# A change to a kernel

A Trainium2 kernel in Tile. Each change is traced through the code before it is run; then its result is given, and at the end why.

## The reference

~~~python
import numpy as np
import jax
import jax.numpy as jnp
def _softmax(x, axis=-1):
    return jax.nn.softmax(x, axis=axis)
def _gelu(x):
    return jax.nn.gelu(x, approximate=True)
def _silu(x):
    return jax.nn.silu(x)
def _sigmoid(x):
    return jax.nn.sigmoid(x)
def _layernorm(x, axis=-1, eps=1e-05):
    m = jnp.mean(x, axis=axis, keepdims=True)
    v = jnp.var(x, axis=axis, keepdims=True)
    return (x - m) / jnp.sqrt(v + eps)
def _scatter_add(tgt, idx, src, axis=0):
    return tgt.at[idx].add(src)
def _segment_sum(src, seg, n):
    return jax.ops.segment_sum(src, seg, n)
kernel_name = 'mk_macaron_d1_jaxref_r8_032874'
def setup_inputs(seed: int=0):
    np.random.seed(seed)
    _w = jnp.asarray
    def _L0_attn_setup():
        import jax, jax.numpy as jnp
        import numpy as np
        BATCH, SEQ, D_MODEL, N_HEADS, D_HEAD = (2, 256, 256, 16, 128)
        ATTN_SCALE = np.sqrt(D_HEAD).astype(np.float32)
        IGNORE = jnp.float32(-100000.0)
        key = jax.random.key(seed)
        ks = jax.random.split(key, 5)
        init = 1.0 / np.sqrt(D_MODEL)
        return {'x': jax.random.normal(ks[0], (BATCH, SEQ, D_MODEL), jnp.float32), 'W_Q': jax.random.normal(ks[1], (N_HEADS, D_MODEL, D_HEAD), jnp.float32) * init, 'W_K': jax.random.normal(ks[2], (N_HEADS, D_MODEL, D_HEAD), jnp.float32) * init, 'W_V': jax.random.normal(ks[3], (N_HEADS, D_MODEL, D_HEAD), jnp.float32) * init, 'W_O': jax.random.normal(ks[4], (N_HEADS, D_HEAD, D_MODEL), jnp.float32) * init, 'b_Q': jnp.zeros((N_HEADS, D_HEAD), jnp.float32), 'b_K': jnp.zeros((N_HEADS, D_HEAD), jnp.float32), 'b_V': jnp.zeros((N_HEADS, D_HEAD), jnp.float32), 'b_O': jnp.zeros((D_MODEL,), jnp.float32)}
    _L0_attn_in = _L0_attn_setup()
    def _L0_ffn_setup():
        import jax, jax.numpy as jnp
        import numpy as np
        H = 256
        E = 8
        TOP_K = 2
        I_MOE = 176
        I_SH = 704
        BS, NT = (2, 64)
        key = jax.random.key(seed)
        ks = jax.random.split(key, 7)
        s = lambda d: (1.0 / np.sqrt(d)).astype(np.float32)
        return {'hidden_states': jax.random.normal(ks[0], (BS, NT, H), jnp.float32), 'gate_w': jax.random.normal(ks[1], (E, H), jnp.float32) * s(H), 'w1': jax.random.normal(ks[2], (E, 2 * I_MOE, H), jnp.float32) * s(H), 'w2': jax.random.normal(ks[3], (E, H, I_MOE), jnp.float32) * s(I_MOE), 'shared_gate_up_w': jax.random.normal(ks[4], (2 * I_SH, H), jnp.float32) * s(H), 'shared_down_w': jax.random.normal(ks[5], (H, I_SH), jnp.float32) * s(I_SH), 'shared_gate_w': jax.random.normal(ks[6], (1, H), jnp.float32) * s(H)}
    _L0_ffn_in = _L0_ffn_setup()
    _d = {'L0_attn_x': _L0_attn_in['x'], 'L0_attn_W_Q': _L0_attn_in['W_Q'], 'L0_attn_W_K': _L0_attn_in['W_K'], 'L0_attn_W_V': _L0_attn_in['W_V'], 'L0_attn_W_O': _L0_attn_in['W_O'], 'L0_attn_b_Q': _L0_attn_in['b_Q'], 'L0_attn_b_K': _L0_attn_in['b_K'], 'L0_attn_b_V': _L0_attn_in['b_V'], 'L0_attn_b_O': _L0_attn_in['b_O'], 'L0_ffn_gate_w': _L0_ffn_in['gate_w'], 'L0_ffn_w1': _L0_ffn_in['w1'], 'L0_ffn_w2': _L0_ffn_in['w2'], 'L0_ffn_shared_gate_up_w': _L0_ffn_in['shared_gate_up_w'], 'L0_ffn_shared_down_w': _L0_ffn_in['shared_down_w'], 'L0_ffn_shared_gate_w': _L0_ffn_in['shared_gate_w']}
    _x0 = _d['L0_attn_x']
    _d['L0_attn_x'] = jax.random.normal(jax.random.fold_in(jax.random.key(seed), 1), (4, 256, 256), dtype=_x0.dtype)
    del _x0
    return _d
def reference(L0_attn_x, L0_attn_W_Q, L0_attn_W_K, L0_attn_W_V, L0_attn_W_O, L0_attn_b_Q, L0_attn_b_K, L0_attn_b_V, L0_attn_b_O, L0_ffn_gate_w, L0_ffn_w1, L0_ffn_w2, L0_ffn_shared_gate_up_w, L0_ffn_shared_down_w, L0_ffn_shared_gate_w):
    def _L0_attn_ref(x, W_Q, W_K, W_V, W_O, b_Q, b_K, b_V, b_O):
        import jax, jax.numpy as jnp
        import numpy as np
        BATCH, SEQ, D_MODEL, N_HEADS, D_HEAD = (2, 256, 256, 16, 128)
        ATTN_SCALE = np.sqrt(D_HEAD).astype(np.float32)
        IGNORE = jnp.float32(-100000.0)
        q = jnp.einsum('bpd,hde->bphe', x, W_Q) + b_Q
        k = jnp.einsum('bpd,hde->bphe', x, W_K) + b_K
        v = jnp.einsum('bpd,hde->bphe', x, W_V) + b_V
        scores = jnp.einsum('bqhe,bkhe->bhqk', q, k) / ATTN_SCALE
        S = x.shape[1]
        causal = jnp.tril(jnp.ones((S, S), bool))
        scores = jnp.where(causal, scores, IGNORE)
        attn = jax.nn.softmax(scores, axis=-1)
        z = jnp.einsum('bkhe,bhqk->bqhe', v, attn)
        out = jnp.einsum('bqhe,hed->bqd', z, W_O) + b_O
        return out
    def _L0_ffn_ref(hidden_states, gate_w, w1, w2, shared_gate_up_w, shared_down_w, shared_gate_w):
        import jax, jax.numpy as jnp
        import numpy as np
        H = 256
        E = 8
        TOP_K = 2
        I_MOE = 176
        I_SH = 704
        BS, NT = (2, 64)
        bs, nt, h = hidden_states.shape
        x = hidden_states.reshape(-1, h)
        T = x.shape[0]
        gu = x @ shared_gate_up_w.T
        g, u = jnp.split(gu, 2, axis=-1)
        shared = jax.nn.silu(g) * u @ shared_down_w.T
        shared = jax.nn.sigmoid(x @ shared_gate_w.T) * shared
        logits = x @ gate_w.T
        probs = jax.nn.softmax(logits.astype(jnp.float32), axis=-1)
        top_w, top_i = jax.lax.top_k(probs, TOP_K)
        top_w = top_w / jnp.sum(top_w, axis=-1, keepdims=True)
        combine = jnp.zeros((T, E), top_w.dtype).at[jnp.arange(T)[:, None], top_i].set(top_w)
        gu_e = jnp.einsum('th,eih->tei', x, w1)
        ge, ue = jnp.split(gu_e, 2, axis=-1)
        he = jax.nn.silu(ge) * ue
        ye = jnp.einsum('tei,ehi->teh', he, w2)
        out = jnp.einsum('teh,te->th', ye, combine.astype(x.dtype)) + shared
        return out.reshape(bs, nt, h)
    x = L0_attn_x
    x = x + 0.5 * _L0_ffn_ref(_layernorm(x, axis=-1), L0_ffn_gate_w, L0_ffn_w1, L0_ffn_w2, L0_ffn_shared_gate_up_w, L0_ffn_shared_down_w, L0_ffn_shared_gate_w)
    x = x + _L0_attn_ref(_layernorm(x, axis=-1), L0_attn_W_Q, L0_attn_W_K, L0_attn_W_V, L0_attn_W_O, L0_attn_b_Q, L0_attn_b_K, L0_attn_b_V, L0_attn_b_O)
    x = x + 0.5 * _L0_ffn_ref(_layernorm(x, axis=-1), L0_ffn_gate_w, L0_ffn_w1, L0_ffn_w2, L0_ffn_shared_gate_up_w, L0_ffn_shared_down_w, L0_ffn_shared_gate_w)
    return x
_drawn_inputs = setup_inputs
def setup_inputs(seed=0):
    import zlib
    import numpy as np
    out = dict(_drawn_inputs(seed))
    spreads = {'L0_attn_b_Q': (0.0, 0.1),
     'L0_attn_b_K': (0.0, 0.1),
     'L0_attn_b_V': (0.0, 0.1),
     'L0_attn_b_O': (0.0, 0.1)}
    factors = {}
    for name, (base, spread) in spreads.items():
        noise = np.random.default_rng([zlib.crc32(name.encode()), seed]).standard_normal(out[name].shape)
        drawn = base * np.exp(spread * noise) if base else spread * noise
        out[name] = jnp.asarray(drawn.astype(out[name].dtype))
    for name, factor in factors.items():
        out[name] = (out[name] * factor).astype(out[name].dtype)
    return out
~~~

## The kernel

This version passes the check below.

~~~python
import math
from contextlib import ExitStack
import concourse.bass as bass
import concourse.tile as tile
from concourse import mybir
from concourse.masks import make_identity
from concourse._compat import with_exitstack
F32 = mybir.dt.float32
F32R = mybir.dt.float32r
BF16 = mybir.dt.bfloat16
I32 = mybir.dt.int32
AF = mybir.ActivationFunctionType
ALU = mybir.AluOpType
AX = mybir.AxisListType
P = 128
B, S, D = 4, 256, 256
H, DH = 16, 128
E, IM, ISH = 8, 176, 704
NT = B * S // P
TPB = 4
NB = NT // TPB
TB = TPB * P
DC = D // P
GU = 2 * IM
REST = IM - P
HALF = 64
NSC = ISH // P
GH = 2
NG = H // GH
SLOT_TILES = 2 * NT + E - 1
NEG = -1.0e30
LN_EPS = 1e-5
SCALE = 1.0 / math.sqrt(DH)
CONSTS = {
    "ident": P, "before": P, "iota": P, "mask": 3 * P, "rank": NT * E, "thr": E * NT,
    "edge": SLOT_TILES + 1, "tok": 2 * NT,
}
@with_exitstack
def tile_macaron(
    ctx: ExitStack,
    tc: tile.TileContext,
    x,
    w_route,
    w_gu,
    w_down,
    w_sgu,
    w_sdown,
    w_heads,
    b_qkv,
    b_o,
    consts,
    out,
):
    nc = tc.nc
    const = ctx.enter_context(tc.tile_pool(name="const", bufs=1))
    work = ctx.enter_context(tc.tile_pool(name="work", bufs=2))
    small = ctx.enter_context(tc.tile_pool(name="small", bufs=1))
    psum = ctx.enter_context(tc.tile_pool(name="psum", bufs=2, space=bass.MemoryType.PSUM))
    dram = ctx.enter_context(tc.tile_pool(name="dram", bufs=1, space=bass.MemoryType.DRAM))
    def ps_a(name):
        return psum.tile([P, 512], F32, tag="a", name=name, bufs=4)
    def ps_b(name):
        return psum.tile([P, 512], F32, tag="b", name=name)
    def ps_c(name):
        return psum.tile([P, 512], F32, tag="c", name=name)
    normed = dram.tile([B * S, D], F32, name="normed")
    results = dram.tile([SLOT_TILES * P, D], F32, name="results")
    def keep(name, shape, dtype=F32):
        return const.tile(list(shape), dtype, tag=name, name=name)
    def carve(area, start, shape, dtype=None):
        size = math.prod(shape)
        if dtype == BF16:
            size //= 2
        v = area[:, start : start + size]
        if dtype is not None:
            v = v.bitcast(dtype)
        if len(shape) == 2:
            v = v.rearrange("p (a b) -> p a b", b=shape[1])
        elif len(shape) == 3:
            v = v.rearrange("p (a b c) -> p a b c", b=shape[1], c=shape[2])
        return v
    W = DC * GH * DH
    m = {}
    def area(name, phase, size, dtype):
        return work.tile([P, size], dtype, tag=name, name=f"{name}_{phase}", bufs=1)
    def area_a(phase):
        t = area("area_a", phase, E * DC * GU, F32R)
        if phase != 2:
            m["w1lo"] = t.rearrange("p (e i) -> p e i", e=E)
            m["w1lo_flat"] = t
            return
        m["wqk0"] = [[carve(t, (q * 2 + i) * W, [DC, GH * DH]) for i in range(2)] for q in range(2)]
        m["wo"] = [carve(t, (4 + i) * W, [GH, D]) for i in range(2)]
        m["wv"] = [carve(t, (6 + i) * W, [DC, GH * DH]) for i in range(2)]
        m["z"] = [[carve(t, 8 * W + i * TB, [TB]) for i in range(2)]]
    def area_b(phase):
        t1 = area("area_b1", phase, 6 * TB, F32R)
        t2 = area("area_b2", phase, 5 * TB, F32 if phase == 2 else F32R)
        if phase != 2:
            m["hid"] = [carve((t1, t2)[i // 6], i % 6 * TB, [TB]) for i in range(11)]
            return
        m["wqk1"] = [[carve(t1, (q * 2 + i) * W, [DC, GH * DH]) for i in range(2)] for q in range(2)]
        m["z"].append([carve(t1, 4 * W + i * TB, [TB]) for i in range(2)])
        m["v"] = [carve(t2, 2 * b * TB, [TPB, GH * DH]) for b in range(2)]
        m["aT"] = [carve(t2, 4 * TB, [3 * P])]
    def area_c(phase):
        t1 = area("area_c1", phase, 2688, F32 if phase == 2 else F32R)
        t2 = area("area_c2", phase, 1536, F32)
        if phase == 2:
            m["q"] = [carve(t1, b * TB, [TB]) for b in range(2)]
            m["k"] = [carve(t1, (2 + b) * TB, [TB]) for b in range(2)]
            m["aT"].append(carve(t1, 4 * TB, [3 * P]))
            m["s"] = [carve(t2, b * 3 * P, [3, P]) for b in range(4)]
            return
        m["xgT"] = [[carve(t1, (b * 2 + i) * D, [DC, P]) for i in range(2)] for b in range(3)]
        m["hT"] = [carve(t1, 1536 + b * 384, [2, P]) for b in range(3)]
        m["hL"] = [carve(t1, 1536 + b * 384 + 256, [P]) for b in range(3)]
        m["xg"] = [carve(t2, b * D, [D]) for b in range(4)]
        m["y"] = [carve(t2, 1024 + b * D, [D]) for b in range(2)]
        J = SLOT_TILES
        m["past"] = carve(t2, 0, [2 * NT, J + 1])
        m["here"] = carve(t2, 2 * NT * (J + 1), [2, 2 * NT, J], BF16)
        m["at"] = carve(t2, 1024, [2, NT, E])
    xt = [keep(f"x{blk}", [P, TPB, D]) for blk in range(NB)]
    def load_x(blk, t0, t1):
        rows = slice((blk * TPB + t0) * P, (blk * TPB + t1) * P)
        nc.sync.dma_start(xt[blk][:, t0:t1, :], x[rows, :].rearrange("(t p) d -> p t d", p=P))
    cst = keep("cst", [P, sum(CONSTS.values())])
    part, at = {}, 0
    for name, size in CONSTS.items():
        part[name] = cst[:, at : at + size]
        at += size
    ident = part["ident"]
    mask = part["mask"].rearrange("p (b k) -> p b k", k=P)
    rank = part["rank"].rearrange("p (t e) -> p t e", e=E)
    thr = part["thr"].rearrange("p (e j) -> p e j", e=E)
    tok = part["tok"].rearrange("p (i t) -> p i t", i=2)
    def split(raw, hi, lo, lo_eng=None):
        nc.scalar.copy(hi, raw)
        (lo_eng or nc.vector).tensor_tensor(lo, raw, hi, ALU.subtract)
    def staged(name, shape, src, queue):
        t = work.tile(shape, F32, tag="stage", name=name, bufs=3)
        queue.dma_start(t, src)
        return t
    half = keep("half", [P, TPB])
    nc.gpsimd.memset(half, -0.5)
    wr = [keep(f"wr{i}", [P, DC, P], F32R) for i in range(2)]
    for i in range(2):
        nc.gpsimd.memset(wr[i].bitcast(F32), 0.0)
    def router_weights():
        raw = staged("wr_raw", [P, DC, E + 1], w_route, nc.sync)
        split(raw, wr[0][:, :, : E + 1], wr[1][:, :, : E + 1])
    wsgu = [keep(f"wsgu{i}", [P, 11, DC, P], F32R) for i in range(2)]
    def sgu_weights(c):
        n = slice(c, min(c + 2, 11))
        raw = staged(f"sgu{c}", [P, n.stop - n.start, DC, P], w_sgu[:, n], nc.sync)
        split(raw, wsgu[0][:, n], wsgu[1][:, n])
    wsdown = [keep(f"wsdown{i}", [P, NSC + 1, D], F32R) for i in range(2)]
    def sdown_weights(c):
        n = slice(c, c + 2)
        raw = staged(f"sdown{c}", [P, 2, D], w_sdown[:, n], nc.sync)
        split(raw, wsdown[0][:, n], wsdown[1][:, n])
    one8 = keep("one8", [P, E])
    nc.gpsimd.memset(one8, 1.0)
    ones = keep("ones", [P, P], BF16)
    nc.gpsimd.memset(ones, 1.0)
    hid = [keep(f"hid{i}", [P, 2 * P]) for i in range(2)]
    for t in hid:
        nc.gpsimd.memset(t[:, P:], 0.0)
    w1hi = keep("w1hi", [P, E, DC * GU], F32R)
    w2 = [keep(f"w2{i}", [P, E, 2, D], F32R) for i in range(2)]
    before = keep("before", [P, P], BF16)
    def gu_weights(n, e, lo_eng):
        raw = staged(f"w1_{n}_{e}", [P, DC * GU], w_gu[:, e, :], nc.sync)
        if n == 1:
            nc.scalar.copy(w1hi[:, e], raw)
        lo_eng.tensor_tensor(m["w1lo"][:, e], raw, w1hi[:, e], ALU.subtract)
    def down_weights(e, lo_eng):
        raw = staged(f"w2_{e}", [P, 2, D], w_down[e], nc.sync)
        split(raw, w2[0][:, e], w2[1][:, e], lo_eng)
    def passes(ps, ws, xs, start, stop):
        for i, (a, b) in enumerate(((0, 0), (0, 1), (1, 0))):
            nc.tensor.matmul(ps, ws[a], xs[b], start=start and i == 0, stop=stop and i == 2)
    xT = [[keep(f"xT{blk}{i}", [P, DC, TB], F32R) for i in range(2)] for blk in range(NB)]
    xn = {}
    mvs, rss = {}, {}
    def stats(blk, n, tt):
        nm = f"{n}_{blk}"
        if tt == 0:
            mvs[blk] = small.tile([P, TPB, 2], F32, tag="mv", name=f"mv_{nm}", bufs=2)
        st = small.tile([P, 6], F32, tag="st", name=f"st_{nm}_{tt}", bufs=4)
        nc.vector.bn_stats(st, xt[blk][:, tt, :])
        return lambda: nc.vector.bn_aggr(mvs[blk][:, tt, :], st)
    def root(blk, n):
        rss[blk] = rs = small.tile([P, TPB], F32, tag="rs", name=f"rs_{n}_{blk}", bufs=2)
        nc.vector.tensor_scalar(rs, mvs[blk][:, :, 1], LN_EPS, None, ALU.add)
        nc.gpsimd.tensor_tensor(rs, rs, half, ALU.pow)
    def measure(blk, n):
        for f in [stats(blk, n, tt) for tt in range(TPB)]:
            f()
        root(blk, n)
    def norm(blk, n):
        xn[n, blk] = t = work.tile([P, TPB, D], F32, tag="xn", name=f"xn_{n}_{blk}", bufs=1)
        for tt in range(TPB):
            nc.vector.tensor_scalar(
                t[:, tt, :], xt[blk][:, tt, :], mvs[blk][:, tt, 0:1], rss[blk][:, tt : tt + 1],
                ALU.subtract, ALU.mult,
            )
        if n != 2:
            nc.sync.dma_start(
                normed[blk * TB : (blk + 1) * TB, :].rearrange("(t p) d -> p t d", p=P), t
            )
    def turn(blk, n):
        pts = [ps_b(f"lnp_{n}_{blk}_{dc}") for dc in range(DC)]
        for dc in range(DC):
            for tt in range(TPB):
                nc.tensor.transpose(
                    pts[dc][:, tt * P : (tt + 1) * P], xn[n, blk][:, tt, dc * P : (dc + 1) * P], ident
                )
            nc.scalar.copy(xT[blk][0][:, dc, :], pts[dc])
            nc.vector.tensor_tensor(xT[blk][1][:, dc, :], pts[dc], xT[blk][0][:, dc, :], ALU.subtract)
    lg = {}
    lT = {}
    def stat(n, name, shape=(P, NT), dt=F32):
        return small.tile(list(shape), dt, tag=name, name=f"{name}_{n}")
    def logits(blk, n):
        pl = ps_b(f"pl_{n}_{blk}")
        for dc in range(DC):
            passes(pl, [w[:, dc, :] for w in wr], [t[:, dc, :] for t in xT[blk]], dc == 0, dc == DC - 1)
        lT[blk] = work.tile([P, TB], F32, tag="h", name=f"lT_{n}_{blk}")
        nc.vector.tensor_copy(lT[blk][: E + 1, :], pl[: E + 1, :])
    def logits_turn(blk, n):
        if blk == 0:
            lg[n] = stat(n, "lg", (P, NT, E + 1))
        pt = ps_b(f"plt_{n}_{blk}")
        for tt in range(TPB):
            nc.tensor.transpose(
                pt[:, tt * 16 : tt * 16 + E + 1], lT[blk][: E + 1, tt * P : (tt + 1) * P],
                ident[: E + 1, : E + 1],
            )
        nc.vector.tensor_copy(
            lg[n][:, blk * TPB : (blk + 1) * TPB, :],
            pt[:, : TPB * 16].rearrange("p (t e) -> p t e", e=16)[:, :, : E + 1],
        )
    def route(n):
        lo = lg[n][:, :, :E]
        oh = stat(n, "oh", (P, 2, NT, E))
        gates = stat(n, "gates", (P, 3, NT))
        def spread(t):
            return t.unsqueeze(2).to_broadcast([P, NT, E])
        def first_max(src, k, oh_k):
            m = stat(n, f"m{k}")
            nc.vector.tensor_reduce(m, src, AX.X, ALU.max)
            eq = stat(n, "eq", (P, NT, E))
            nc.vector.tensor_tensor(eq, src, spread(m), ALU.is_equal)
            nc.vector.tensor_mul(eq, eq, rank)
            r = stat(n, "r")
            nc.vector.tensor_reduce(r, eq, AX.X, ALU.max)
            nc.vector.tensor_tensor(oh_k, eq, spread(r), ALU.is_equal)
            return m
        m1 = first_max(lo, 1, oh[:, 0])
        rest = stat(n, "rest", (P, NT, E))
        nc.vector.scalar_tensor_tensor(rest, oh[:, 0], -3.0e38, lo, ALU.mult, ALU.add)
        m2 = first_max(rest, 2, oh[:, 1])
        both = stat(n, "both", (P, NT + 1, E), BF16)
        nc.vector.memset(both[:, NT, :], 0.0)
        nc.vector.tensor_tensor(both[:, :NT, :], oh[:, 0], oh[:, 1], ALU.add)
        nc.vector.tensor_sub(gates[:, 0, :], m1, m2)
        nc.vector.tensor_sub(gates[:, 1, :], m2, m1)
        nc.vector.tensor_copy(gates[:, 2, :], lg[n][:, :, E])
        nc.scalar.activation(gates, gates, AF.Tanh, scale=0.5)
        nc.vector.tensor_scalar(gates, gates, 0.25, 0.25, ALU.mult, ALU.add)
        yield gates, None, None
        pr = ps_b(f"pr_{n}")
        nc.tensor.matmul(
            pr[:, : (NT + 1) * E], before, both.rearrange("p t e -> p (t e)"), start=True, stop=False
        )
        for t in range(NT):
            nc.tensor.matmul(
                pr[:, (t + 1) * E : (NT + 1) * E].rearrange("p (t e) -> p t e", e=E),
                ones,
                both[:, t : t + 1, :].to_broadcast([P, NT - t, E]),
                start=False,
                stop=t == NT - 1,
            )
        rk = stat(n, "rk", (P, NT + 1, E))
        nc.vector.tensor_copy(rk, pr[:, : (NT + 1) * E].rearrange("p (t e) -> p t e", e=E))
        more = stat(n, "more", (P, E, NT))
        nc.vector.tensor_tensor(
            more, rk[:, NT, :].unsqueeze(2).to_broadcast([P, E, NT]), thr, ALU.is_gt
        )
        nt_e = stat(n, "nt_e", (P, E))
        nc.vector.tensor_reduce(nt_e, more, AX.X, ALU.add)
        end = stat(n, "end", (P, E))
        nc.vector.tensor_tensor_scan(end, one8, nt_e, 0.0, ALU.mult, ALU.add)
        first = stat(n, "first", (P, E))
        nc.vector.tensor_sub(first, end, nt_e)
        nc.vector.scalar_tensor_tensor(
            rk[:, :NT, :], first.unsqueeze(1).to_broadcast([P, NT, E]), float(P), rk[:, :NT, :],
            ALU.mult, ALU.add,
        )
        atk = m["at"]
        nc.vector.tensor_tensor(
            atk, oh, rk[:, :NT, :].unsqueeze(1).to_broadcast([P, 2, NT, E]), ALU.mult
        )
        slot = stat(n, "slot", (P, 2 * NT))
        nc.vector.tensor_reduce(slot, atk.rearrange("p k t e -> p (k t) e"), AX.X, ALU.add)
        J = SLOT_TILES
        past = m["past"]
        nc.vector.tensor_tensor(
            past,
            slot.unsqueeze(2).to_broadcast([P, 2 * NT, J + 1]),
            part["edge"].unsqueeze(1).to_broadcast([P, 2 * NT, J + 1]),
            ALU.is_ge,
        )
        tiles = stat(n, "tiles", (P, 2 * NT))
        nc.vector.tensor_reduce(tiles, past, AX.X, ALU.add)
        place = stat(n, "place", (P, 2 * NT))
        nc.vector.scalar_tensor_tensor(place, tiles, -float(P), slot, ALU.mult, ALU.add)
        nc.vector.tensor_scalar(place, place, float(P), None, ALU.add)
        yield gates, None, None
        nc.vector.tensor_tensor(past[:, :, :J], past[:, :, :J], past[:, :, 1:], ALU.subtract)
        here = m["here"]
        for i in range(2):
            for k in range(2):
                ts = slice(k * NT, (k + 1) * NT)
                nc.vector.tensor_tensor(
                    here[:, i, ts, :], past[:, ts, :J],
                    tok[:, i, :].unsqueeze(2).to_broadcast([P, NT, J]), ALU.mult,
                )
        lanes = work.tile([P, 2 * NT, P], BF16, tag="xn", name=f"lanes_{n}", bufs=1)
        for k in range(2):
            ts = slice(k * NT, (k + 1) * NT)
            nc.vector.tensor_tensor(
                lanes[:, ts, :],
                place[:, ts].unsqueeze(2).to_broadcast([P, NT, P]),
                part["iota"].unsqueeze(1).to_broadcast([P, NT, P]),
                ALU.is_equal,
            )
        yield gates, None, None
        pi = ps_b(f"pi_{n}")
        for t in range(2 * NT):
            nc.tensor.matmul(
                pi[:, : 2 * J].rearrange("p (i j) -> p i j", i=2),
                lanes[:, t, :], here[:, :, t, :], start=t == 0, stop=t == 2 * NT - 1,
            )
        token = stat(n, "token", (P, J), I32)
        with nc.allow_low_precision("whole numbers below 1024"):
            nc.vector.tensor_reduce(
                token, pi[:, : 2 * J].rearrange("p (i j) -> p j i", i=2), AX.X, ALU.add
            )
        done = stat(n, "done", (1, J, E))
        nc.vector.tensor_scalar(end[0:1], end[0:1], float(P), None, ALU.mult)
        nc.vector.tensor_tensor(
            done, end[0:1].unsqueeze(1).to_broadcast([1, J, E]),
            part["edge"][0:1, :J].unsqueeze(2).to_broadcast([1, J, E]), ALU.is_le,
        )
        ex = stat(n, "ex", (1, J))
        nc.vector.tensor_reduce(ex, done, AX.X, ALU.add)
        expert = stat(n, "expert", (1, J), I32)
        nc.vector.tensor_scalar(expert, ex, float(E - 1), None, ALU.min)
        slot_i = stat(n, "slot_i", (P, 2 * NT), I32)
        nc.vector.tensor_copy(slot_i, slot)
        yield gates, (expert, token), slot_i
    def fetch(j, token):
        nc.gpsimd.indirect_dma_start(
            out=m["xg"][j % 4],
            out_offset=None,
            in_=normed[:, :],
            in_offset=bass.IndirectOffsetOnAxis(ap=token[:, j : j + 1], axis=0),
            bounds_check=B * S - 1,
            oob_is_err=True,
        )
    def expert_a(n, j):
        pt = ps_b(f"pxg_{n}_{j}")
        for dc in range(DC):
            nc.tensor.transpose(
                pt[:, dc * P : (dc + 1) * P], m["xg"][j % 4][:, dc * P : (dc + 1) * P], ident
            )
        pt3 = pt[:, :D].rearrange("p (c t) -> p c t", c=DC)
        t = m["xgT"][j % 3]
        nc.scalar.copy(t[0], pt3)
        nc.vector.tensor_tensor(t[1], pt3, t[0], ALU.subtract)
    w1f = w1hi.rearrange("p e i -> p (e i)")
    w2f = [w.rearrange("p e c d -> p (e c d)") for w in w2]
    chosen = {}
    def expert_b(n, j, expert):
        chosen[j] = e = nc.tensor.value_load(expert[0:1, j : j + 1], min_val=0, max_val=E - 1)
        pg = ps_a(f"pg_{n}_{j}")
        for dc in range(DC):
            cols = bass.ds(e * (DC * GU) + dc * GU, GU)
            passes(
                pg[:, :GU], [t[:, dc, :] for t in m["xgT"][j % 3]], [w1f[:, cols], m["w1lo_flat"][:, cols]],
                dc == 0, dc == DC - 1,
            )
        sl = work.tile([P, IM], F32, tag="sl", name=f"sl_{n}_{j}")
        nc.scalar.activation(sl, pg[:, :IM], AF.Silu)
        h = hid[j % 2]
        nc.vector.tensor_mul(h[:, :P], sl[:, :P], pg[:, IM : IM + P])
        nc.vector.tensor_mul(
            h[:, P:].rearrange("p (i r) -> p i r", i=2)[:, :, :REST],
            sl[:, P:].unsqueeze(1).to_broadcast([P, 2, REST]),
            pg[:, IM + P : GU].unsqueeze(1).to_broadcast([P, 2, REST]),
        )
    def expert_c(n, j):
        ph = ps_c(f"ph_{n}_{j}")
        for c in range(2):
            nc.tensor.transpose(
                ph[:, c * P : (c + 1) * P], hid[j % 2][:, c * P : (c + 1) * P], ident
            )
        t = m["hT"][j % 3]
        nc.scalar.copy(t.rearrange("p c t -> p (c t)"), ph[:, : 2 * P])
        nc.vector.tensor_tensor(m["hL"][j % 3], ph[:, :P], t[:, 0, :], ALU.subtract)
        nc.vector.tensor_tensor(t[HALF:, 1, :], ph[HALF:, P : 2 * P], t[HALF:, 1, :], ALU.subtract)
    def expert_d(n, j):
        e = chosen[j]
        py = ps_a(f"py_{n}_{j}")
        at = [bass.ds(e * (2 * D) + c * D, D) for c in range(2)]
        t = m["hT"][j % 3]
        passes(py[:, :D], (t[:, 0, :], m["hL"][j % 3]), [w[:, at[0]] for w in w2f], True, False)
        for i in range(2):
            nc.tensor.matmul(py[:, :D], t[:, 1, :], w2f[i][:, at[1]], start=False, stop=i == 1)
        nc.scalar.copy(m["y"][j % 2], py[:, :D])
        nc.sync.dma_start(results[j * P : (j + 1) * P, :], m["y"][j % 2])
    back = {}
    def fetch_back(t, n, slot):
        for k in range(2):
            if t < 2:
                g = m["xg"][2 * t + k]
            else:
                g = work.tile([P, D], F32, tag="back", name=f"back_{n}_{t}_{k}", bufs=4)
            back[t, k] = g
            nc.gpsimd.indirect_dma_start(
                out=g,
                out_offset=None,
                in_=results[:, :],
                in_offset=bass.IndirectOffsetOnAxis(
                    ap=slot[:, k * NT + t : k * NT + t + 1], axis=0
                ),
                bounds_check=SLOT_TILES * P - 1,
                oob_is_err=True,
            )
    def combine(t, gates):
        xx = xt[t // TPB][:, t % TPB, :]
        for k in range(2):
            nc.vector.scalar_tensor_tensor(
                xx, back[t, k], gates[:, k, t : t + 1], xx, ALU.mult, ALU.add
            )
    def shared_up(blk, n):
        xs = xT[blk]
        for i, c in enumerate((NSC, *range(NSC))):
            nm = f"{n}_{blk}_{c}"
            last = c == NSC
            ps = []
            for k in range(1 if last else 2):
                p = ps_a(f"psh_{nm}_{k}")
                for dc in range(DC):
                    passes(
                        p, [w[:, 2 * c + k, dc, :] for w in wsgu], [t[:, dc, :] for t in xs],
                        dc == 0, dc == DC - 1,
                    )
                ps.append(p)
                if k == 0 and not last:
                    yield
            h = work.tile([P, TB], F32, tag="h", name=f"h_{nm}")
            hi = m["hid"][0 if last else 2 * c + 1]
            if last:
                up = slice(HALF, P)
                nc.scalar.activation(h[up], ps[0][:HALF], AF.Silu)
                nc.vector.tensor_mul(h[up], h[up], ps[0][up])
                nc.vector.tensor_copy(hi[up], h[up])
                nc.scalar.copy(hi[:HALF], hi[up])
                nc.vector.tensor_tensor(hi[up], h[up], hi[up], ALU.subtract)
            else:
                nc.scalar.activation(h, ps[0], AF.Silu)
                nc.vector.tensor_mul(h, h, ps[1])
                split(h, hi, m["hid"][2 * c + 2])
            yield
    def shared_down(blk, n, tt, gates):
        cols = slice(tt * P, (tt + 1) * P)
        po = ps_c(f"pso_{n}_{blk}_{tt}")
        for i in range(2):
            nc.tensor.matmul(
                po[:, :D], m["hid"][0][:, cols], wsdown[i][:, NSC, :], start=i == 0, stop=False
            )
        for c in range(NSC):
            passes(
                po[:, :D], [t[:, cols] for t in m["hid"][2 * c + 1 : 2 * c + 3]],
                [w[:, c, :] for w in wsdown], False, c == NSC - 1,
            )
        xx = xt[blk][:, tt, :]
        t = blk * TPB + tt
        nc.vector.scalar_tensor_tensor(xx, po[:, :D], gates[:, 2, t : t + 1], xx, ALU.mult, ALU.add)
    bqkv = keep("bqkv", [P, 3, H])
    bq, bk, bv = (bqkv[:, i, :] for i in range(3))
    bo = keep("bo", [P, D])
    def biases():
        nc.sync.dma_start(bqkv, b_qkv)
        nc.sync.dma_start(bo, b_o.partition_broadcast(P))
    raws = {}
    def load_head(g, name):
        raws[name] = staged(f"w{name}_raw{g}", [P, 2, GH * DH], w_heads[g, "qkvo".index(name)], nc.sync)
    def split_head(g, name):
        w = {"q": m[f"wqk{g % 2}"][0], "k": m[f"wqk{g % 2}"][1], "v": m["wv"], "o": m["wo"]}[name]
        split(raws[name], w[0], w[1], nc.gpsimd)
    units = [(g, blk, j) for g in range(NG) for blk in range(NB) for j in range(GH)]
    def project(i, name):
        g, blk, j = units[i]
        h = g * GH + j
        w = m[f"wqk{g % 2}"]["qk".index(name)]
        pp = ps_a(f"p{name}_{blk}_{h}")
        for dc in range(DC):
            passes(
                pp, [t[:, dc, j * DH : (j + 1) * DH] for t in w], [t[:, dc, :] for t in xT[blk]],
                dc == 0, dc == DC - 1,
            )
        if name == "q":
            nc.scalar.activation(m["q"][i % 2], pp, AF.Identity, bias=bq[:, h : h + 1])
        else:
            nc.vector.tensor_scalar(m["k"][i % 2], pp, bk[:, h : h + 1], None, ALU.add)
    def values(i, b):
        g, blk, _ = units[i]
        pv = ps_a(f"pv_{blk}_{g}_{b}")
        for k in range(2):
            cols = slice((2 * b + k) * P, (2 * b + k + 1) * P)
            for dc in range(DC):
                passes(
                    pv[:, k * GH * DH : (k + 1) * GH * DH], [t[:, dc, cols] for t in xT[blk]],
                    [w[:, dc, :] for w in m["wv"]], dc == 0, dc == DC - 1,
                )
        nc.scalar.copy(
            m["v"][i // GH % 2][:, 2 * b : 2 * b + 2, :], pv.rearrange("p (t e) -> p t e", t=2)
        )
    sums = {}
    def scores(i, b):
        o = b * S
        nm = f"{i}_{b}"
        q, k = m["q"][i % 2], m["k"][i % 2]
        ps = ps_b(f"ps_{nm}")
        nc.tensor.matmul(ps[:, 0:P], q[:, o : o + P], k[:, o : o + P], start=True, stop=True)
        nc.tensor.matmul(ps[:, P : 3 * P], q[:, o + P : o + S], k[:, o : o + S], start=True, stop=True)
        s = m["s"][(2 * i + b) % 4]
        flat = s.rearrange("p b k -> p (b k)")
        mflat = mask.rearrange("p b k -> p (b k)")
        mx = small.tile([P, 2], F32, tag="mx", name=f"mx_{nm}", bufs=4)
        parts = (slice(0, P), slice(P, 3 * P))
        for r, cols in enumerate(parts):
            nc.vector.tensor_tensor_reduce(
                out=flat[:, cols], in0=ps[:, cols], in1=mflat[:, cols], scale=1.0, scalar=NEG,
                op0=ALU.add, op1=ALU.max, accum_out=mx[:, r : r + 1],
            )
        nc.vector.tensor_scalar(mx, mx, -SCALE, None, ALU.mult)
        sums[b] = sm = small.tile([P, 2], F32, tag="sums", name=f"sums_{nm}", bufs=4)
        for r, cols in enumerate(parts):
            nc.scalar.activation(
                flat[:, cols], flat[:, cols], AF.Exp, bias=mx[:, r : r + 1], scale=SCALE,
                accum_out=sm[:, r : r + 1],
            )
    def soften(i, b):
        flat = m["s"][(2 * i + b) % 4].rearrange("p b k -> p (b k)")
        nc.vector.reciprocal(sums[b], sums[b])
        for r, cols in enumerate((slice(0, P), slice(P, 3 * P))):
            nc.vector.tensor_scalar(flat[:, cols], flat[:, cols], sums[b][:, r : r + 1], None, ALU.mult)
    def turn_scores(i, b):
        pt = ps_c(f"pt_{i}_{b}")
        for r in range(3):
            nc.tensor.transpose(pt[:, r * P : (r + 1) * P], m["s"][(2 * i + b) % 4][:, r, :], ident)
        a = m["aT"][b]
        if b == 0:
            nc.scalar.copy(a, pt[:, : 3 * P])
        else:
            nc.vector.tensor_copy(a, pt[:, : 3 * P])
    def weigh(i):
        g, blk, j = units[i]
        h = g * GH + j
        pz = ps_a(f"pz_{i}")
        v = m["v"][i // GH % 2]
        for b in range(2):
            o = b * S
            a = m["aT"][b]
            vs = [v[:, 2 * b + k, j * DH : (j + 1) * DH] for k in range(2)]
            nc.tensor.matmul(pz[:, o : o + S], vs[0], a[:, : 2 * P], start=True, stop=False)
            nc.tensor.matmul(pz[:, o + P : o + S], vs[1], a[:, 2 * P :], start=False, stop=True)
        zi = m["z"][j]
        nc.scalar.activation(zi[0], pz, AF.Identity, bias=bv[:, h : h + 1])
        nc.vector.scalar_tensor_tensor(zi[1], pz, bv[:, h : h + 1], zi[0], ALU.add, ALU.subtract)
    def project_out(i, b):
        g, blk, _ = units[i]
        po = ps_a(f"po_{blk}_{g}_{b}")
        for k in range(2):
            cols = slice((2 * b + k) * P, (2 * b + k + 1) * P)
            for j in range(GH):
                passes(
                    po[:, k * D : (k + 1) * D], [t[:, cols] for t in m["z"][j]],
                    [w[:, j, :] for w in m["wo"]], j == 0, j == GH - 1,
                )
        xx = xt[blk][:, 2 * b : 2 * b + 2, :].rearrange("p t d -> p (t d)")
        nc.vector.tensor_add(xx, po, xx)
    def attention_step(i, extra=()):
        extra = dict(extra)
        def do(k):
            for f in extra.get(k, ()):
                f()
        j = units[i][2]
        nxt = i + 1 if i + 1 < len(units) else None
        scores(i, 0)
        scores(i, 1)
        do(0)
        if nxt:
            project(nxt, "q")
        soften(i, 0)
        do(1)
        if nxt:
            project(nxt, "k")
        soften(i, 1)
        do(2)
        def others(b):
            if j == 0 and i > 0:
                project_out(i - 2, b)
            elif j == 1 and nxt:
                values(nxt, b)
        others(0)
        turn_scores(i, 0)
        turn_scores(i, 1)
        do(3)
        others(1)
        do(4)
        weigh(i)
        do(5)
    def add_bo(blk):
        nc.vector.tensor_add(xt[blk], xt[blk], bo.unsqueeze(1).to_broadcast([P, TPB, D]))
    def up_then_down(blk, n, state):
        yield from shared_up(blk, n)
        for tt in range(TPB):
            shared_down(blk, n, tt, state["gates"])
            yield
    def weave(main, steps, plan):
        for i in range(steps):
            if next(main, main) is main:
                break
            for f in plan.get(i, ()):
                f()
    def ffn(n, ahead, plan, tail_plan):
        state = {}
        def routing():
            if "steps" not in state:
                state["steps"] = route(n)
            state["gates"], tiles, state["slot"] = next(state["steps"])
            if tiles:
                state["expert"], state["token"] = tiles
        def first_fetches():
            for j in range(4):
                fetch(j, state["token"])
        act = {
            "measure": lambda blk: measure(blk, n),
            "norm": lambda blk: norm(blk, n),
            "turn": lambda blk: turn(blk, n),
            "logits": lambda blk: logits(blk, n),
            "lturn": lambda blk: logits_turn(blk, n),
            "route": lambda _: routing(),
            "fetch": lambda _: first_fetches(),
            "a": lambda j: expert_a(n, j),
        }
        def planned(plan):
            return {
                k: [f if callable(f) else (lambda f=f: act[f[0]](f[1])) for f in fs]
                for k, fs in plan.items()
            }
        count = 11 + TPB
        weave(up_then_down(0, n, state), count, planned(plan))
        rest = up_then_down(1, n, state)
        weave(rest, ahead, {k - count: v for k, v in planned(plan).items()})
        J = SLOT_TILES
        for j in range(J + 2):
            if j + 4 < J:
                fetch(j + 4, state["token"])
            if j < J:
                expert_b(n, j, state["expert"])
            if 1 <= j <= J:
                expert_c(n, j - 1)
            if j + 2 < J:
                expert_a(n, j + 2)
            if j >= 2:
                expert_d(n, j - 2)
        weave(rest, count, tail_plan(state))
    def also(plan, more):
        for k, fs in more:
            plan.setdefault(k, []).extend(fs)
        return plan
    def heads(g, *names):
        return [lambda n=n: load_head(g, n) for n in names]
    def splits(g, *names):
        return [lambda n=n: split_head(g, n) for n in names]
    for area_x in (area_a, area_b, area_c):
        area_x(1)
    load_x(0, 0, 2)
    load_x(0, 2, 4)
    measure(0, 1)
    nc.sync.dma_start(cst[:, :P], consts[:, :P])
    sgu_weights(10)
    router_weights()
    norm(0, 1)
    sgu_weights(0)
    load_x(1, 0, 4)
    nc.sync.dma_start(cst[:, P:], consts[:, P:])
    turn(0, 1)
    def tail1(state):
        gates, slot = state["gates"], state["slot"]
        def come(t):
            combine(t, gates)
            stats(t // TPB, 2, t % TPB)()
        state1.update(state, come=come)
        area_a(2)
        for t in range(TPB):
            fetch_back(t, 1, slot)
        return {
            0: heads(0, "q", "k", "v"),
            1: splits(0, "q"),
            2: splits(0, "k"),
            3: [lambda: come(0), *splits(0, "v"), *heads(0, "o")],
            5: [lambda: come(1)],
            6: splits(0, "o"),
            7: [lambda: come(2)],
            8: [lambda: come(3), lambda: root(0, 2)],
            9: [lambda: [fetch_back(TPB + t, 1, slot) for t in range(TPB)], lambda: norm(0, 2)],
            10: [lambda: turn(0, 2)],
        }
    state1 = {}
    plan = {
        0: [("measure", 1)],
        1: [lambda: sgu_weights(2), ("norm", 1)],
        2: [("turn", 1), ("logits", 0)],
        3: [lambda: sgu_weights(4), ("lturn", 0)],
        4: [("logits", 1)],
        5: [lambda: sgu_weights(6), ("lturn", 1)],
        6: [("route", 0), lambda: nc.vector.tensor_copy(before, part["before"])],
        7: [lambda: sgu_weights(8)],
        8: [("route", 0), lambda: sdown_weights(4)],
        9: [("route", 0), lambda: sdown_weights(0)],
        10: [lambda: sdown_weights(2)],
        12: [("route", 0), ("fetch", 0), biases],
        16: [("a", 0)],
        17: [("a", 1)],
    }
    also(plan, [(3 + e, [lambda e=e: gu_weights(1, e, nc.gpsimd)]) for e in range(E)])
    also(plan, [(8 + e, [lambda e=e: down_weights(e, nc.vector)]) for e in range(E)])
    ffn(1, 3, plan, tail1)
    area_b(2)
    area_c(2)
    project(0, "q")
    project(0, "k")
    values(0, 0)
    for tt in range(TPB):
        state1["come"](TPB + tt)
    root(1, 2)
    values(0, 1)
    last = len(units) - 1
    for i in range(last + 1):
        g, r = divmod(i, 4)
        extra = {}
        if i == 0:
            extra = {1: [lambda: norm(1, 2)], 3: [lambda: turn(1, 2)], 5: [lambda: add_bo(0)]}
        if i == 1:
            extra = {5: [lambda: add_bo(1)]}
        if g + 1 < NG:
            also(extra, {
                0: [(2, heads(g + 1, "q", "k")), (5, splits(g + 1, "q"))],
                1: [(2, splits(g + 1, "k")), (5, heads(g + 1, "v"))],
                2: [(2, splits(g + 1, "v"))],
                3: [],
            }[r])
        if g > 0 and r == 0:
            also(extra, [(4, heads(g, "o"))])
        if g > 0 and r == 1:
            also(extra, [(1, splits(g, "o"))])
        if i == last:
            extra = {
                2: [lambda: measure(0, 3)], 4: [lambda: norm(0, 3)], 5: [lambda: turn(0, 3)]
            }
        attention_step(i, extra)
    for b in range(2):
        project_out(last - 1, b)
    for area_x in (area_a, area_b, area_c):
        area_x(3)
    def tail3(state):
        gates, slot = state["gates"], state["slot"]
        def finish(t):
            combine(t, gates)
            if t < TPB:
                write(t)
        for t in range(NT):
            fetch_back(t, 3, slot)
        return {
            3: [lambda: finish(0)],
            5: [lambda: finish(1)],
            7: [lambda: finish(2)],
            8: [lambda: finish(3)],
            9: [lambda: finish(4)],
            10: [lambda: write(4), lambda: finish(5)],
            11: [lambda: write(5), lambda: finish(6)],
            12: [lambda: write(6), lambda: finish(7)],
            13: [lambda: write(7)],
        }
    def write(t):
        nc.sync.dma_start(out[t * P : (t + 1) * P, :], xt[t // TPB][:, t % TPB, :])
    plan = {
        0: [("measure", 1)],
        1: [("logits", 0)],
        2: [("norm", 1)],
        3: [("lturn", 0)],
        4: [("turn", 1)],
        5: [("logits", 1)],
        6: [("lturn", 1)],
        7: [("route", 0)],
        9: [("route", 0)],
        10: [("route", 0)],
        13: [("route", 0), ("fetch", 0)],
        15: [("a", 0), ("a", 1)],
    }
    also(plan, [(e, [lambda e=e: gu_weights(3, e, nc.gpsimd)]) for e in range(E)])
    ffn(3, 1, plan, tail3)
def kernel(**inputs):
    import numpy as np
    import concourse.bacc as bacc
    from concourse.bass_utils import run_bass_kernel_spmd
    a = {n.removeprefix("L0_"): np.asarray(v) for n, v in inputs.items()}
    w1 = a["ffn_w1"].transpose(2, 0, 1)
    w1 = w1.reshape(DC, P, E, GU).transpose(1, 2, 0, 3)
    sgu = a["ffn_shared_gate_up_w"]
    g, u = sgu[:ISH], sgu[ISH:]
    n = NSC * P
    chunks = np.stack([g[:n].reshape(NSC, P, D), u[:n].reshape(NSC, P, D)], axis=1)
    sgu = np.concatenate([chunks.reshape(2 * n, D), g[n:], u[n:]], axis=0)
    sgu = sgu.reshape(2 * NSC + 1, P, DC, P).transpose(3, 0, 2, 1)
    route = np.concatenate([a["ffn_gate_w"], a["ffn_shared_gate_w"]], axis=0)
    w2 = a["ffn_w2"].transpose(0, 2, 1)
    rest = np.pad(w2[:, P:], ((0, 0), (0, HALF - REST), (0, 0)))
    down = np.stack([w2[:, :P], np.concatenate([rest, rest], axis=1)], axis=2)
    sdown = a["ffn_shared_down_w"].T
    sdown = np.concatenate([sdown, sdown[n:]], axis=0).reshape(NSC + 1, P, D).transpose(1, 0, 2)
    heads = [
        a[f"attn_W_{n}"].reshape(NG, GH, DC, P, DH).transpose(0, 3, 2, 1, 4).reshape(NG, P, DC, GH * DH)
        for n in "QKV"
    ]
    heads.append(a["attn_W_O"].reshape(NG, GH, DH, D).transpose(0, 2, 1, 3))
    heads = np.stack(heads, axis=1)
    arrays = {
        "x": a["attn_x"].reshape(B * S, D),
        "w_route": route.T.reshape(DC, P, E + 1).transpose(1, 0, 2),
        "w_gu": w1.reshape(P, E, DC * GU),
        "w_down": down,
        "w_sgu": sgu,
        "w_sdown": sdown,
        "w_heads": heads,
        "b_qkv": np.stack([a[f"attn_b_{n}"].T for n in "QKV"], axis=1),
        "b_o": a["attn_b_O"],
    }
    row = np.arange(P)
    consts = {
        "ident": np.eye(P),
        "before": row[:, None] < row[None, :],
        "iota": np.tile(row, (P, 1)),
        "mask": np.concatenate([NEG * (row[:, None] < row[None, :] - o) for o in (0, P, 0)], axis=1),
        "rank": np.tile(E - np.arange(E), (P, NT)),
        "thr": np.tile(P * np.arange(NT), (P, E)),
        "edge": np.tile(P * np.arange(SLOT_TILES + 1), (P, 1)),
        "tok": np.concatenate([row[:, None].repeat(NT, axis=1), np.tile(P * np.arange(NT), (P, 1))], axis=1),
    }
    arrays["consts"] = np.concatenate([consts[n] for n in CONSTS], axis=1).astype(np.float32)
    arrays = {f"in_{n}": np.ascontiguousarray(v) for n, v in arrays.items()}
    nc = bacc.Bacc("TRN2", target_bir_lowering=False, num_devices=1)
    args = [
        nc.dram_tensor(n, v.shape, mybir.dt.from_np(v.dtype), kind="ExternalInput").ap()
        for n, v in arrays.items()
    ]
    out = nc.dram_tensor("out", (B * S, D), F32, kind="ExternalOutput").ap()
    with tile.TileContext(nc) as tc:
        tile_macaron(tc, *args, out)
    r = run_bass_kernel_spmd(nc, [arrays], core_ids=[0])
    return r.results[0]["out"].reshape(B, S, D)
~~~

## The check

Each version is built for the chip and then run in the instruction-level simulator with its race detector on. The run must end, and the outputs must be finite and agree with the reference within bounds. A version can fail by a data race, a semaphore race, a deadlock, NaN or inf, wrong values, a read of memory that it has not written, or a refusal by the build. The simulator fills memory that was never written with NaN and refuses most reads of bytes that still belong to an earlier tile. Tile gives a tile its slot at its first write; tiles of one tag take their slots in the order in which the code first writes them, while other ready work may be reordered; a deadlock over slots is found when the kernel is built.

## Change 1, to the kernel above

~~~diff
--- before.py
+++ after.py
@@ -755,6 +755,8 @@
     root(1, 2)
     values(0, 1)
     last = len(units) - 1
+    attn_order = tc.manual_schedule(engines={mybir.EngineType.PE, mybir.EngineType.DVE, mybir.EngineType.Activation})
+    attn_order.__enter__()
     for i in range(last + 1):
         g, r = divmod(i, 4)
         extra = {}
@@ -778,6 +780,7 @@
                 2: [lambda: measure(0, 3)], 4: [lambda: norm(0, 3)], 5: [lambda: turn(0, 3)]
             }
         attention_step(i, extra)
+    attn_order.__exit__(None, None, None)
     for b in range(2):
         project_out(last - 1, b)
     for area_x in (area_a, area_b, area_c):
@@ -817,8 +820,8 @@
         13: [("route", 0), ("fetch", 0)],
         15: [("a", 0), ("a", 1)],
     }
-    also(plan, [(e, [lambda e=e: gu_weights(3, e, nc.gpsimd)]) for e in range(E)])
-    ffn(3, 1, plan, tail3)
+    also(plan, [(3 + e, [lambda e=e: gu_weights(3, e, nc.gpsimd)]) for e in range(E)])
+    ffn(3, 3, plan, tail3)
 def kernel(**inputs):
     import numpy as np
     import concourse.bacc as bacc
~~~

### Trace

1. The hunks in order.
 - Hunk 1 enters `tc.manual_schedule(engines={PE, DVE, Activation})` before the attention loop. No buffer, shape or tag changes; the issue order of three engines is pinned.
 - Hunk 2 leaves that context after the loop, before the final `project_out(last - 1, b)`.
 - Hunk 3 moves `gu_weights(3, e, nc.gpsimd)` from plan keys 0..7 to 3..10. It touches tag "stage" (bufs=3) and area_a phase 3.
 - Hunk 3 also changes `ffn(3, 1, plan, tail3)` to `ffn(3, 3, plan, tail3)`: the argument `ahead`.

2. Hunks 1 and 2: can program order on PE, DVE and ACT block on a slot? A block needs a first write placed no later than the last access of the tile whose slot it takes.
 - `units` has 8·2·2 = 32 entries, last = 31.
 - Tag b (2 bufs): `scores(i,0)` and `scores(i,1)` take both slots, and their readers, the `tensor_tensor_reduce` calls, are written inside `scores`. At i=0 `turn(1,2)` takes two more; its copies are in `turn`.
 - Tag c: two `pt` tiles in `turn_scores`, each copied at once. Tag a: each `pp`, `pv`, `po`, `pz` is evacuated in its own function.
 - "sums" has 4 bufs with two per step, and `soften` reads them in the same step. No such inversion appears.

3. Tag "stage" in the loop, for a middle group g=3. At r=0, q and k are loaded at point 2, o at 4, q split at 5: three live slots. At r=1, o is split at 1, k at 2, v loaded at 5; at r=2, v is split at 2. Every fourth load has an earlier split, so the queue on ACT is not stuck. Last trip i=31: `measure(0,3)` follows `project_out(28, b)`, made at i=30 for block 0. What the context manager does beyond ordering is left out of the printed code.

4. Hunk 3, first half: does w1lo arrive before its reader? `m["w1lo"][:, e]` is written at keys 3..10 of the first weave, all below count = 11 + 4 = 15. The reader is `expert_b`, which comes after both weaves. `if n == 1` skips w1hi, which persists in const. All eight keys run, so this half closes.

5. Hunk 3, second half: how many steps does `up_then_down` yield? NSC = 704 // 128 = 5. `shared_up` yields once for the last chunk (`if k == 0 and not last` is false) and twice for each of 5 chunks: 11. Four `shared_down` yields follow: 15 in all. The first weave uses all 15 for block 0.

6. Block 1's generator `rest`: `weave(rest, ahead, ...)` now takes steps 0, 1, 2, running plan key 15 at its first trip: `("a", 0), ("a", 1)`. Fetches came at key 13, so xg is written. Keys 16 and 17 are empty. 12 steps remain.

7. After the experts, `weave(rest, count, tail_plan(state))` tries 15 trips. Trips i = 0..11 consume the 12 remaining steps. At i = 12, `if next(main, main) is main: break` fires before `for f in plan.get(i, ())`. Are entries beyond 11 needed?
 - `tail3` has `12: [lambda: write(6), lambda: finish(7)]` and `13: [lambda: write(7)]`.
 - Under ahead=1, 14 steps remained, i = 0..13, so both ran. Now neither runs.

8. Is there another writer of those rows? `finish(t)` calls `write(t)` only for `t < TPB`, so tiles 0..3; write(4) is at key 10 and write(5) at key 11. The only DMA to `out` is in `write`. Rows 6·128 to 8·128 − 1, 768..1023, are never stored: half of batch 3's neighbour split aside, exactly the whole of batch 3. `finish(7)` is lost too.

9. Correction to step 8's wording: batch 3 spans rows 768..1023, so precisely batch 3 is missing and nothing else.
 The remaining tail entries are sound: `shared_down(1, n, 0)` falls at i=8 and tt=1 at i=9, before write(4) at 10 and write(5) at 11. `tail1` ends at key 10 with 12 steps available, so ffn(1, 3, ...) loses nothing.

10. Weighing: the ordering contexts show no cycle, and the moved weights arrive in time. The lost writes are certain on every schedule, since the break is taken while the program is traced. Nothing on the chip reads `out`, so the run should end normally, leaving 256 rows of output unwritten. Never-written memory holds NaN, so the forecast is non-finite values in the output. Finite wrong values would follow only if the output buffer were filled beforehand, which no printed line does.

Verdict before the run: it produces NaN or inf (chance of passing: 3 in 100).

### Result

The version produced NaN or inf.

~~~text
output 0 (4, 256, 256): relative error nan (under 2e-2 is asked for); farthest at (3, 0, 0): nan for 4.94468879699707; 65536 of 262144 elements are not finite
~~~

## Trying a fix

Step 7 found it: `weave` breaks at trip 12, so keys 12 and 13 of `tail3` never run. The 65536 non-finite elements, starting at (3, 0, 0), are tiles 6 and 7: 256 rows of 256. Their entries need key 11, after the last `shared_down`.

~~~diff
--- before.py
+++ after.py
@@ -801,7 +801,8 @@
             9: [lambda: finish(4)],
             10: [lambda: write(4), lambda: finish(5)],
-            11: [lambda: write(5), lambda: finish(6)],
-            12: [lambda: write(6), lambda: finish(7)],
-            13: [lambda: write(7)],
+            11: [
+                lambda: write(5), lambda: finish(6), lambda: write(6),
+                lambda: finish(7), lambda: write(7),
+            ],
         }
     def write(t):
~~~

Trips 8 to 11 run `shared_down(1, n, tt)` for tt 0 to 3, so at key 11 tiles 6 and 7 already hold the shared part; each `finish` then precedes its `write`. No buffer or tag is added, and `ahead` stays 3. The remaining risk is a wrong value among the finite rows, hidden by the nan error, since the message gives no error for those rows alone. That seems unlikely. Chance of passing: 95 in 100.

The patched version passed the check.

The run confirms that three extra entries at key 11 store all rows with the ordering context and `ahead` kept; the patched version was not run on a chip. It cures the fault, giving up the last trips' spread of stores and combines. "Their entries need key 11" is false for tile 6: its `shared_down` is at trip 10. Of tile 7's entries only `write(7)` must wait for trip 11, since `combine` and `shared_down` each only add to `xx`. `tail1` needs no mending. None of the three hunks was run alone.

## Why change 1 failed

What decides is in the code: a tail plan is looked up only after a successful `next`, so its entries must lie below the number of yields left. `ffn(3, 1, plan, tail3)` protected these lines, because it left 14 yields and so reached key 13. The NaN fill comes from the check's description.

A chip would be harmed too (not run): the emitted program holds no store to those rows, so they would keep whatever the buffer held.

The trace in hindsight. Step 7 decided it, resting on the count in steps 5 and 6. Recounted, these hold.

Step 8's words "half of batch 3's neighbour split aside" are false; step 9 already corrected them.

What steps 1 to 3 say of the issue order rests on `manual_schedule`, whose body is not printed; the patched version passed with it in place. The doubt in step 10, NaN or finite wrong values, is settled by the result. The trace named no second fault, and the patched version showed none.

To carry over. When a change alters the steps left to a `weave` or the keys of its plan, count the yields left and check that the highest key not taken over by a following `weave` is below both that count and `steps`, because entries at or above either that no following `weave` takes are dropped silently while the program is traced.
